# Ordering of one-hot rebuilds on VectorE against the table look-ups on TensorE in a raw-semaphore recommender kernel

A Trainium2 kernel in raw Bass, reviewed for correctness before it was run.

## The reference

~~~python
import numpy as np
import jax
import jax.numpy as jnp
def _softmax(x, axis=-1):
    return jax.nn.softmax(x, axis=axis)
def _gelu(x):
    return jax.nn.gelu(x, approximate=True)
def _silu(x):
    return jax.nn.silu(x)
def _sigmoid(x):
    return jax.nn.sigmoid(x)
def _layernorm(x, axis=-1, eps=1e-05):
    m = jnp.mean(x, axis=axis, keepdims=True)
    v = jnp.var(x, axis=axis, keepdims=True)
    return (x - m) / jnp.sqrt(v + eps)
def _scatter_add(tgt, idx, src, axis=0):
    return tgt.at[idx].add(src)
def _segment_sum(src, seg, n):
    return jax.ops.segment_sum(src, seg, n)
kernel_name = 'mk_rec_standalone_d1_rec_r8_69416d'
def setup_inputs(seed: int=0):
    np.random.seed(seed)
    _w = jnp.asarray
    def _rec_inputs():
        import jax
        import jax.numpy as jnp
        _rk = jax.random.key(seed)
        r_dense = -0.00338568 + 1.0005 * jax.random.normal(jax.random.fold_in(_rk, 1), (2048, 13), jnp.float32)
        r_s0 = jax.random.randint(jax.random.fold_in(_rk, 2), (2048,), 13, 999973, jnp.int32)
        r_s1 = jax.random.randint(jax.random.fold_in(_rk, 3), (2048,), 17, 199980, jnp.int32)
        r_s2 = jax.random.randint(jax.random.fold_in(_rk, 4), (2048,), 9, 99996, jnp.int32)
        r_s3 = jax.random.randint(jax.random.fold_in(_rk, 5), (2048,), 0, 375, jnp.int32)
        r_s4 = jax.random.randint(jax.random.fold_in(_rk, 6), (2048,), 0, 375, jnp.int32)
        r_s5 = jax.random.randint(jax.random.fold_in(_rk, 7), (2048,), 0, 1000, jnp.int32)
        r_s6 = jax.random.randint(jax.random.fold_in(_rk, 8), (2048,), 0, 500, jnp.int32)
        r_s7 = jax.random.randint(jax.random.fold_in(_rk, 9), (2048,), 0, 100, jnp.int32)
        return (r_dense, r_s0, r_s1, r_s2, r_s3, r_s4, r_s5, r_s6, r_s7)
    r_dense, r_s0, r_s1, r_s2, r_s3, r_s4, r_s5, r_s6, r_s7 = _rec_inputs()
    def _L0_rec_setup():
        import jax, jax.numpy as jnp
        import numpy as np
        B = 2048
        D = 64
        ND = 13
        VOCABS = [125000, 25000, 12500, 375, 375, 1000, 500, 100]
        H_IN = (len(VOCABS) + 1) * D
        key = jax.random.key(seed)
        ks = jax.random.split(key, 40)
        inp = {'dense': jax.random.normal(ks[0], (B, ND), jnp.float32)}
        for i, v in enumerate(VOCABS):
            inp[f's{i}'] = jax.random.randint(ks[1 + i], (B,), 0, v)
            inp[f'E{i}'] = jax.random.normal(ks[9 + i], (v, D), jnp.float32) * 0.01
            inp[f'w{i}'] = jax.random.normal(ks[17 + i], (v, 1), jnp.float32) * 0.01
        inp['wc0'] = jax.random.normal(ks[25], (VOCABS[3] * VOCABS[4], 1), jnp.float32) * 0.01
        inp['wc1'] = jax.random.normal(ks[26], (VOCABS[5] * VOCABS[6], 1), jnp.float32) * 0.01
        inp['Wd_deep'] = jax.random.normal(ks[27], (ND, D), jnp.float32) * 0.05
        inp['Wd_wide'] = jax.random.normal(ks[28], (ND, 1), jnp.float32) * 0.05
        inp['W1'] = jax.random.normal(ks[29], (H_IN, 512), jnp.float32) * 0.02
        inp['W2'] = jax.random.normal(ks[30], (512, 256), jnp.float32) * 0.02
        inp['W3'] = jax.random.normal(ks[31], (256, 1), jnp.float32) * 0.02
        inp['bias'] = jnp.zeros((1, 1), jnp.float32)
        return inp
    _L0_rec_all = _L0_rec_setup()
    _L0_rec_in = {k: v for k, v in _L0_rec_all.items() if k in ('E0', 'E1', 'E2', 'E3', 'E4', 'E5', 'E6', 'E7', 'w0', 'w1', 'w2', 'w3', 'w4', 'w5', 'w6', 'w7', 'wc0', 'wc1', 'Wd_deep', 'Wd_wide', 'W1', 'W2', 'W3', 'bias')}
    del _L0_rec_all
    return {'r_dense': r_dense, 'r_s0': r_s0, 'r_s1': r_s1, 'r_s2': r_s2, 'r_s3': r_s3, 'r_s4': r_s4, 'r_s5': r_s5, 'r_s6': r_s6, 'r_s7': r_s7, 'L0_rec_E0': _L0_rec_in['E0'], 'L0_rec_E1': _L0_rec_in['E1'], 'L0_rec_E2': _L0_rec_in['E2'], 'L0_rec_E3': _L0_rec_in['E3'], 'L0_rec_E4': _L0_rec_in['E4'], 'L0_rec_E5': _L0_rec_in['E5'], 'L0_rec_E6': _L0_rec_in['E6'], 'L0_rec_E7': _L0_rec_in['E7'], 'L0_rec_w0': _L0_rec_in['w0'], 'L0_rec_w1': _L0_rec_in['w1'], 'L0_rec_w2': _L0_rec_in['w2'], 'L0_rec_w3': _L0_rec_in['w3'], 'L0_rec_w4': _L0_rec_in['w4'], 'L0_rec_w5': _L0_rec_in['w5'], 'L0_rec_w6': _L0_rec_in['w6'], 'L0_rec_w7': _L0_rec_in['w7'], 'L0_rec_wc0': _L0_rec_in['wc0'], 'L0_rec_wc1': _L0_rec_in['wc1'], 'L0_rec_Wd_deep': _L0_rec_in['Wd_deep'], 'L0_rec_Wd_wide': _L0_rec_in['Wd_wide'], 'L0_rec_W1': _L0_rec_in['W1'], 'L0_rec_W2': _L0_rec_in['W2'], 'L0_rec_W3': _L0_rec_in['W3'], 'L0_rec_bias': _L0_rec_in['bias']}
def reference(r_dense, r_s0, r_s1, r_s2, r_s3, r_s4, r_s5, r_s6, r_s7, L0_rec_E0, L0_rec_E1, L0_rec_E2, L0_rec_E3, L0_rec_E4, L0_rec_E5, L0_rec_E6, L0_rec_E7, L0_rec_w0, L0_rec_w1, L0_rec_w2, L0_rec_w3, L0_rec_w4, L0_rec_w5, L0_rec_w6, L0_rec_w7, L0_rec_wc0, L0_rec_wc1, L0_rec_Wd_deep, L0_rec_Wd_wide, L0_rec_W1, L0_rec_W2, L0_rec_W3, L0_rec_bias):
    import jax
    import jax.numpy as jnp
    def _L0_rec_ref(dense, s0, s1, s2, s3, s4, s5, s6, s7, E0, E1, E2, E3, E4, E5, E6, E7, w0, w1, w2, w3, w4, w5, w6, w7, wc0, wc1, Wd_deep, Wd_wide, W1, W2, W3, bias):
        import jax, jax.numpy as jnp
        import numpy as np
        B = 2048
        D = 64
        ND = 13
        VOCABS = [125000, 25000, 12500, 375, 375, 1000, 500, 100]
        H_IN = (len(VOCABS) + 1) * D
        S = [s0, s1, s2, s3, s4, s5, s6, s7]
        E = [E0, E1, E2, E3, E4, E5, E6, E7]
        w = [w0, w1, w2, w3, w4, w5, w6, w7]
        wide = dense @ Wd_wide
        for si, wi in zip(S, w):
            wide = wide + wi[si]
        wide = wide + wc0[S[3] * VOCABS[4] + S[4]]
        wide = wide + wc1[S[5] * VOCABS[6] + S[6]]
        deep_in = jnp.concatenate([dense @ Wd_deep] + [Ei[si] for Ei, si in zip(E, S)], axis=1)
        h = jax.nn.relu(deep_in @ W1)
        h = jax.nn.relu(h @ W2)
        deep = h @ W3
        return bias + deep + wide
    y = _L0_rec_ref(r_dense, r_s0, r_s1, r_s2, r_s3, r_s4, r_s5, r_s6, r_s7, L0_rec_E0, L0_rec_E1, L0_rec_E2, L0_rec_E3, L0_rec_E4, L0_rec_E5, L0_rec_E6, L0_rec_E7, L0_rec_w0, L0_rec_w1, L0_rec_w2, L0_rec_w3, L0_rec_w4, L0_rec_w5, L0_rec_w6, L0_rec_w7, L0_rec_wc0, L0_rec_wc1, L0_rec_Wd_deep, L0_rec_Wd_wide, L0_rec_W1, L0_rec_W2, L0_rec_W3, L0_rec_bias)
    return y
_drawn_inputs = setup_inputs
def setup_inputs(seed=0):
    import zlib
    import numpy as np
    out = dict(_drawn_inputs(seed))
    spreads = {}
    factors = {'L0_rec_E0': 8.0,
     'L0_rec_E1': 8.0,
     'L0_rec_E2': 8.0,
     'L0_rec_E3': 8.0,
     'L0_rec_E4': 8.0,
     'L0_rec_E5': 8.0,
     'L0_rec_E6': 8.0,
     'L0_rec_E7': 8.0,
     'L0_rec_Wd_deep': 7.114,
     'L0_rec_W1': 5.509,
     'L0_rec_W2': 5.635,
     'L0_rec_W3': 5.254,
     'L0_rec_w0': 22.994,
     'L0_rec_w1': 7.08,
     'L0_rec_w2': 8.0,
     'L0_rec_w3': 8.0,
     'L0_rec_w4': 8.0,
     'L0_rec_w5': 8.0,
     'L0_rec_w6': 8.0,
     'L0_rec_w7': 8.0,
     'L0_rec_wc0': 8.0,
     'L0_rec_wc1': 8.0}
    for name, (base, spread) in spreads.items():
        noise = np.random.default_rng([zlib.crc32(name.encode()), seed]).standard_normal(out[name].shape)
        drawn = base * np.exp(spread * noise) if base else spread * noise
        out[name] = jnp.asarray(drawn.astype(out[name].dtype))
    for name, factor in factors.items():
        out[name] = (out[name] * factor).astype(out[name].dtype)
    return out
~~~

## The kernel before

This version failed with a data race:

~~~text
RaceCondition: Single-core race (core 0)
WRITE(onehot) without proper synchronization with prior op READ(onehot) which is PE instruction #201, but this WRITE is only synchronized with PE instructions through #192.
Prior Instruction I-1101 :  PE Matmult wait:S[io_dve]>=3 out=[dt.float32@io_ps1_set:[[512, 32], [1, 512]]] in=[dt.bfloat16@onehot_set+1:[[19456, 128], [2, 512]], dt.bfloat16@look_w_parts_set:[[608, 128], [1, 32]]] start_tensor_calc=True stop_tensor_calc=False tile_size=(128, 32) tile_position=(0, 0) 
Current Instruction I-681 : DVE TensorScalarPtr wait:S[onehot_used]>=2 out=[dt.float32r@onehot_set:[[9728, 128], [1, 512]]] in=[dt.float16@idx_bc_set+1024:[[10240, 128], [1, 512]], dt.float32@row_id_set:[[8, 128], [1, 1]]] op0=AluOpType.is_equal reverse0=False op1=AluOpType.bypass reverse1=False apply_transpose=False is_tensor_scalar_addr=False is_scalar_tensor_tensor=False is_tensor_tensor_scan=False negate_second_output=False  update:S[onehot_ready]++1
~~~

~~~python
import numpy as np
import concourse.bass as bass
from concourse import mybir
from contextlib import ExitStack
P = 128
BATCH = 2048
D = 64
ND = 13
VOCABS = [125000, 25000, 12500, 375, 375, 1000, 500, 100]
H1, H2 = 512, 256
GATHERED = [0, 1, 2]
LOOKED_UP = [3, 4, 6, 7, 5]
FIELDS = GATHERED + LOOKED_UP
NG, NL, NF = len(GATHERED), len(LOOKED_UP), len(FIELDS)
ROW = D + 1
CROSSES = [(3, 4), (5, 6)]
NX = len(CROSSES)
SPLIT = 3
TILES = BATCH // P
BLOCK = 512
BT = BLOCK // P
BLOCKS = BATCH // BLOCK
CHUNKS = [-(-VOCABS[f] // P) for f in LOOKED_UP]
CHUNK0 = [sum(CHUNKS[:i]) for i in range(NL)]
NCH = sum(CHUNKS)
CA = CHUNK0[2]
WCOLS = 32
PAIRS = [(0, 1), (2, 5), (3, 4), (6, 7)]
KB = len(PAIRS)
HOME = [next((g, p.index(f)) for g, p in enumerate(PAIRS) if f in p) for f in LOOKED_UP]
W1_ORDER = [2, 3, 0, 1]
M1, M2 = H1 // P, H2 // P
NROWS = SPLIT * SPLIT * ND
DFOLD = 8
IDX_ROWS = NL * TILES
WARM_UP = 6
IO_ORDER = [("spread", 0, i) for i in range(NL)] + [("look", 0, i) for i in range(NL)]
IO_ORDER += [("wide", 0, 0), ("turn", 0, 0), ("turn", 0, 1)]
for _b in range(1, BLOCKS):
    IO_ORDER += [("turn", _b, 0)] + [("look", _b, i) for i in range(NL)] + [("wide", _b, 0), ("turn", _b, 1)]
IO_AT = {use: k for k, use in enumerate(IO_ORDER)}
IO_BANKS = 2
ACT_OPS = {"spread": 1, "look": 2, "wide": 1, "turn": 1}
DVE_OPS = {"spread": 0, "look": 0, "wide": 0, "turn": 1}
def act_count(k):
    return sum(ACT_OPS[use[0]] for use in IO_ORDER[:k + 1])
def dve_count(k):
    return sum(DVE_OPS[use[0]] for use in IO_ORDER[:k + 1])
def program(nc, index, index_rows, dense_t, big, small, small_w, wc, wd_rep_t, wd_wide, w1, w2, w3, bias, out):
    f32, bf16, f16, i32 = mybir.dt.float32, mybir.dt.bfloat16, mybir.dt.float16, mybir.dt.int32
    f32r = mybir.dt.float32r
    ALU, ACT, AX = mybir.AluOpType, mybir.ActivationFunctionType, mybir.AxisListType
    dense_dram = nc.dram_tensor("dense_dram", (SPLIT, ND, BATCH), bf16, kind="Internal").ap()
    idx_dram = nc.dram_tensor("idx_dram", (NL, BATCH), f16, kind="Internal").ap()
    with ExitStack() as ctx:
        def sb(name, shape, dt):
            return ctx.enter_context(nc.sbuf_tensor(name, shape, dt))
        def pb(name, shape):
            return ctx.enter_context(nc.psum_tensor(name, shape, f32))
        def sem(name):
            return ctx.enter_context(nc.semaphore(name))
        idx_raw = sb("idx_raw", [P, NF, TILES], i32)
        idx_pair = sb("idx_pair", [P, NX, TILES], f32)
        idx_wrap = sb("idx_wrap", [P, NF + NX, TILES], f32)
        idx_sum = sb("idx_sum", [P, NF + NX, TILES], f32)
        vocab = sb("vocab", [P, NF + NX, TILES], f32)
        vocab_last = sb("vocab_last", [P, NF + NX, TILES], f32)
        idx_gather = sb("idx_gather", [P, NG, TILES], i32)
        idx_cross = sb("idx_cross", [P, NX, TILES], i32)
        idx_look = sb("idx_look", [P, NL, BT], f16)
        row_raw = sb("row_raw", [IDX_ROWS, P], i32)
        row_wrap = sb("row_wrap", [IDX_ROWS, P], f32)
        row_sum = sb("row_sum", [IDX_ROWS, P], f32)
        row_idx = sb("row_idx", [IDX_ROWS, P], f16)
        row_size = sb("row_size", [P, 1], f32)
        row_vocab = sb("row_vocab", [P, 1], f32)
        row_last = sb("row_last", [P, 1], f32)
        idx_bc = sb("idx_bc", [P, NL, BATCH], f16)
        zero = sb("zero", [P, P], f32)
        zero16 = sb("zero16", [P, BLOCK], bf16)
        ident = sb("ident", [P, P], f32)
        ident16 = sb("ident16", [P, P], f16)
        row_id = sb("row_id", [P, max(CHUNKS)], f32)
        table = sb("table", [P, NCH, D], f32)
        table_hl = sb("table_hl", [P, NCH, 2 * D], f32r)
        look_w = sb("look_w", [P, NCH], f32)
        look_w_rest = sb("look_w_rest", [P, NCH], f32)
        look_w_parts = sb("look_w_parts", [P, NCH, WCOLS], bf16)
        onehot = sb("onehot", [P, NCH, BLOCK], f32r)
        dense_sb = sb("dense_sb", [ND * DFOLD, BATCH // DFOLD], f32)
        dense_parts = sb("dense_parts", [ND * DFOLD, SPLIT, BATCH // DFOLD], bf16)
        dense_stack = sb("dense_stack", [NROWS, BATCH], bf16)
        wd_rep = sb("wd_rep", [D, NROWS], f32)
        take_rest = sb("take_rest", [NROWS, SPLIT - 1], f32)
        w1d_sb = sb("w1d_sb", [D, H1], f32)
        wdense = sb("wdense", [NROWS, H1 + 1], f32)
        wdense_parts = sb("wdense_parts", [NROWS, SPLIT - 1, H1 + 1], bf16)
        wdense_stack = sb("wdense_stack", [NROWS, H1 + 1], bf16)
        w1_sb = sb("w1_sb", [P, KB, H1], f32)
        w1_hi = sb("w1_hi", [P, KB, H1], f32r)
        w1_lo = sb("w1_lo", [P, KB, H1], f32r)
        w2_sb = sb("w2_sb", [P, M1, H2], f32)
        w2_hi = sb("w2_hi", [P, M1, H2], f32r)
        w2_lo = sb("w2_lo", [P, M1, H2], f32r)
        w3_sb = sb("w3_sb", [P, M2], f32)
        bias_sb = sb("bias_sb", [P, 1], f32)
        x_pair = sb("x_pair", [P, TILES, 2 * ROW], f32)
        x_two = sb("x_two", [P, TILES, ROW], f32)
        xt_hi = [sb(f"xt_hi{h}", [P, KB, BLOCK], f32r) for h in range(2)]
        xt_lo = [sb(f"xt_lo{h}", [P, KB, BLOCK], f32r) for h in range(2)]
        h1_hi = sb("h1_hi", [P, M1, BLOCK], f32r)
        h1_lo = sb("h1_lo", [P, M1, BLOCK], f32r)
        h2 = sb("h2", [P, M2, BLOCK], f32)
        wide_look = [sb(f"wide_look{h}", [P, BLOCK], f32) for h in range(2)]
        h2_first = sb("h2_first", [P, BLOCK], f32)
        h2_w3 = sb("h2_w3", [P, BLOCK], f32)
        ones = sb("ones", [P, 1], f32)
        wide = sb("wide", [P, TILES], f32)
        wide_rows = sb("wide_rows", [P, TILES], f32)
        cross = sb("cross", [P, NX, TILES], f32)
        wide_dense = sb("wide_dense", [P, TILES], f32)
        wide_bias = sb("wide_bias", [P, TILES], f32)
        wide_deep = sb("wide_deep", [P, TILES], f32)
        result = sb("result", [P, TILES], f32)
        io_ps = [pb(f"io_ps{k}", [P, BLOCK]) for k in range(IO_BANKS)]
        l1_ps = [pb(f"l1_ps{m}", [P, BLOCK]) for m in range(M1)]
        l2_ps = pb("l2_ps", [P, BLOCK])
        deep_ps = pb("deep_ps", [P, 2, TILES])
        index_loaded = sem("index_loaded")
        rows_loaded = sem("rows_loaded")
        table_loaded = [sem(f"table_loaded{k}") for k in range(2)]
        look_w_loaded = sem("look_w_loaded")
        dense_loaded = sem("dense_loaded")
        wd_loaded = sem("wd_loaded")
        wide_weight_loaded = sem("wide_weight_loaded")
        w1_loaded = [sem(f"w1_loaded{g}") for g in range(KB)]
        w2_loaded = sem("w2_loaded")
        w3_loaded = sem("w3_loaded")
        bias_loaded = sem("bias_loaded")
        take_rest_ready = sem("take_rest_ready")
        ones_ready = sem("ones_ready")
        zero_ready = sem("zero_ready")
        warm_up_ready = sem("warm_up_ready")
        ident_ready = sem("ident_ready")
        row_id_ready = sem("row_id_ready")
        row_size_ready = sem("row_size_ready")
        row_vocab_ready = sem("row_vocab_ready")
        vocab_ready = sem("vocab_ready")
        look_index_ready = sem("look_index_ready")
        gather_index_ready = sem("gather_index_ready")
        cross_index_ready = sem("cross_index_ready")
        row_index_ready = sem("row_index_ready")
        row_index_stored = sem("row_index_stored")
        index_spread = [sem(f"index_spread{b}") for b in range(BLOCKS)]
        wdense_done, wdense_copied = sem("wdense_done"), sem("wdense_copied")
        table_high, table_low = sem("table_high"), sem("table_low")
        look_w_zeroed, look_w_ready = sem("look_w_zeroed"), sem("look_w_ready")
        dense_rounded, dense_rest, dense_last = sem("dense_rounded"), sem("dense_rest"), sem("dense_last")
        wdense_rounded, wdense_rest, wdense_last = sem("wdense_rounded"), sem("wdense_rest"), sem("wdense_last")
        dense_stored = sem("dense_stored")
        dense_stacked = sem("dense_stacked")
        w1_high, w1_low = sem("w1_high"), sem("w1_low")
        w2_high, w2_low = sem("w2_high"), sem("w2_low")
        rows_gathered = [[sem(f"rows_gathered{b}_{k}") for k in range(2)] for b in range(BLOCKS)]
        cross_gathered = [sem(f"cross_gathered{c}") for c in range(NX)]
        onehot_ready = sem("onehot_ready")
        onehot_used = sem("onehot_used")
        io_full = sem("io_full")
        io_act = sem("io_act")
        io_dve = sem("io_dve")
        l1_done, l1_high, l1_low = sem("l1_done"), sem("l1_high"), sem("l1_low")
        l2_done, h2_ready = sem("l2_done"), sem("h2_ready")
        dense_wide_done = sem("dense_wide_done")
        h2_used = sem("h2_used")
        deep_done = sem("deep_done")
        vector_step = sem("vector_step")
        result_ready = sem("result_ready")
        result_stored = sem("result_stored")
        def halves(b, m):
            return (0, 1) if (b, m) == (BLOCKS - 1, M2 - 1) else (None,)
        def samples(half):
            return slice(0, BLOCK) if half is None else slice(half * BLOCK // 2, (half + 1) * BLOCK // 2)
        def l2_bank(half):
            return l2_ps if half is None else l1_ps[half]
        def io_bank(use):
            return io_ps[IO_AT[use] % IO_BANKS]
        block = ctx.enter_context(nc.Block())
        @block.sync
        def _(sp):
            sp.dma_start(idx_raw[:], index).then_inc(index_loaded, 16)
            sp.dma_start(row_raw[:], index_rows).then_inc(rows_loaded, 16)
            sp.dma_start(table[:, CA:], small[:, CA:]).then_inc(table_loaded[1], 16)
            sp.dma_start(look_w[:], small_w).then_inc(look_w_loaded, 16)
            sp.dma_start(wd_rep[:], wd_rep_t).then_inc(wd_loaded, 16)
            sp.dma_start(w1d_sb[:], w1[0:D, :]).then_inc(wd_loaded, 16)
            sp.dma_start(dense_sb[:], dense_t.rearrange("k (b n) -> (k b) n", b=DFOLD)).then_inc(dense_loaded, 16)
            sp.wait_ge(row_index_ready, 1)
            sp.dma_start(idx_dram.rearrange("f (t p) -> (f t) p", p=P), row_idx[:]).then_inc(row_index_stored, 16)
            sp.dma_start(wdense[:, H1:H1 + 1], wd_wide).then_inc(wide_weight_loaded, 16)
            for g in (0, 1):
                sp.dma_start(w1_sb[:, g, :], w1[D + g * P:D + (g + 1) * P, :]).then_inc(w1_loaded[g], 16)
            sp.wait_ge(row_index_stored, 16)
            for b in range(1, BLOCKS):
                s = slice(b * BLOCK, (b + 1) * BLOCK)
                sp.dma_start(idx_bc[:, :, s], idx_dram[:, s].unsqueeze(0).to_broadcast([P, NL, BLOCK]))\
                  .then_inc(index_spread[b], 16)
            sp.dma_start(w2_sb[:], w2.rearrange("(k p) n -> p k n", p=P)).then_inc(w2_loaded, 16)
            sp.dma_start(w3_sb[:], w3).then_inc(w3_loaded, 16)
            sp.dma_start(bias_sb[:], bias.to_broadcast([P, 1])).then_inc(bias_loaded, 16)
            sp.wait_ge(dense_last, 1)
            sp.dma_start(dense_dram.rearrange("s k (b n) -> (k b) s n", b=DFOLD), dense_parts[:])\
              .then_inc(dense_stored, 16)
            sp.wait_ge(dense_stored, 16)
            for b in range(SPLIT):
                r = b * SPLIT * ND
                sp.dma_start(dense_stack[r:r + SPLIT * ND, :], dense_dram.rearrange("s k n -> (s k) n"))\
                  .then_inc(dense_stacked, 16)
            sp.wait_ge(result_ready, 1)
            sp.dma_start(out, result[:]).then_inc(result_stored, 16)
            sp.wait_ge(result_stored, 16)
        @block.gpsimd
        def _(pool):
            nc.gpsimd.memset(zero[:], 0.0).then_inc(zero_ready, 1)
            nc.gpsimd.iota(row_id[:], pattern=[[P, max(CHUNKS)]], base=0, channel_multiplier=1,
                           allow_small_or_imprecise_dtypes=True).then_inc(row_id_ready, 1)
            pool.wait_ge(zero_ready, 1)
            for m in (ident16, ident):
                nc.gpsimd.affine_select(out=m[:], in_=zero[:], compare_op=ALU.not_equal, fill=1.0, base=0,
                                        pattern=[[-1, P]], channel_multiplier=1).then_inc(ident_ready, 1)
            pool.wait_ge(ident_ready, 2)
            for lo, hi, v in ((0, 32, VOCABS[3]), (32, 64, VOCABS[6]), (64, 128, VOCABS[5])):
                nc.gpsimd.memset(row_size[lo:hi, :], float(v)).then_inc(row_size_ready, 1)
            pool.wait_ge(row_size_ready, 3)
            nc.gpsimd.tensor_copy(row_vocab[:], row_size[:]).then_inc(row_size_ready, 1)
            pool.wait_ge(row_size_ready, 4)
            nc.gpsimd.affine_select(out=row_vocab[32:64, :], in_=row_size[32:64, :], compare_op=ALU.is_gt,
                                    fill=float(VOCABS[7]), base=TILES, pattern=[[0, 1]],
                                    channel_multiplier=-1).then_inc(row_size_ready, 1)
            pool.wait_ge(row_size_ready, 5)
            nc.gpsimd.tensor_scalar(row_last[:], row_vocab[:], 1.0, None, ALU.subtract).then_inc(row_vocab_ready, 1)
            pool.wait_ge(row_vocab_ready, 1)
            nc.gpsimd.memset(ones[:], 1.0).then_inc(ones_ready, 1)
            pool.wait_ge(gather_index_ready, 1)
            for b in range(BLOCKS):
                for t in range(b * BT, (b + 1) * BT):
                    for g in (0, 1):
                        nc.gpsimd.indirect_dma_start(
                            out=x_pair[:, t, g * ROW:(g + 1) * ROW], out_offset=None, in_=big[g],
                            in_offset=bass.IndirectOffsetOnAxis(ap=idx_gather[:, g, t:t + 1], axis=0),
                        ).then_inc(rows_gathered[b][0], 16)
                for t in range(b * BT, (b + 1) * BT):
                    nc.gpsimd.indirect_dma_start(
                        out=x_two[:, t, :], out_offset=None, in_=big[2],
                        in_offset=bass.IndirectOffsetOnAxis(ap=idx_gather[:, 2, t:t + 1], axis=0),
                    ).then_inc(rows_gathered[b][1], 16)
            pool.wait_ge(cross_index_ready, 1)
            for c in range(NX):
                for t in range(TILES):
                    nc.gpsimd.indirect_dma_start(
                        out=cross[:, c, t:t + 1], out_offset=None, in_=wc[c],
                        in_offset=bass.IndirectOffsetOnAxis(ap=idx_cross[:, c, t:t + 1], axis=0),
                    ).then_inc(cross_gathered[c], 16)
        @block.scalar
        def _(act):
            def copy_spread(i):
                act.wait_ge(io_full, IO_AT["spread", 0, i] + 1)
                nc.scalar.copy(idx_bc[:, i, 0:BLOCK], io_bank(("spread", 0, i))[:]).then_inc(io_act, 1)
            def looked(b, i):
                g, half = HOME[i]
                bank, to = io_bank(("look", b, i)), slice(half * D, (half + 1) * D)
                act.wait_ge(io_full, IO_AT["look", b, i] + 1)
                nc.scalar.copy(xt_hi[b % 2][to, g, :], bank[0:D, :]).then_inc(io_act, 1)
                nc.scalar.copy(xt_lo[b % 2][to, g, :], bank[D:2 * D, :]).then_inc(io_act, 1)
            def wide_looked(b):
                act.wait_ge(io_full, IO_AT["wide", b, 0] + 1)
                if b >= 2:
                    act.wait_ge(h2_used, (b - 2) * M2 + 1)
                nc.scalar.copy(wide_look[b % 2][:], io_bank(("wide", b, 0))[:]).then_inc(io_act, 1)
            def turned_hi(b, g):
                use, n = ("turn", b, g), P if g == 0 else D
                act.wait_ge(io_full, IO_AT[use] + 1)
                nc.scalar.copy(xt_hi[b % 2][0:n, g, :], io_bank(use)[0:n, :]).then_inc(io_act, 1)
            def relu1(b, m):
                act.wait_ge(l1_done, b * M1 + m + 1)
                nc.scalar.activation(h1_hi[:, m, :], l1_ps[m][:], ACT.Relu).then_inc(l1_high, 1)
            def relu2(b, m):
                if b > 0:
                    act.wait_ge(h2_used, (b - 1) * M2 + m + 1)
                for half in halves(b, m):
                    act.wait_ge(l2_done, b * M2 + m + 1 + (half == 1))
                    s = samples(half)
                    nc.scalar.activation(h2[:, m, s], l2_bank(half)[:, s], ACT.Relu).then_inc(h2_ready, 1)
            def weight_high(g):
                act.wait_ge(w1_loaded[g], 16)
                nc.scalar.copy(w1_hi[:, g, :], w1_sb[:, g, :]).then_inc(w1_high, 1)
            act.dma_start(table[:, 0:CA], small[:, 0:CA]).then_inc(table_loaded[0], 16)
            for g in (2, 3):
                act.dma_start(w1_sb[:, g, :], w1[D + g * P:D + (g + 1) * P, :]).then_inc(w1_loaded[g], 16)
            act.wait_ge(table_loaded[0], 16)
            nc.scalar.copy(table_hl[:, 0:CA, 0:D], table[:, 0:CA]).then_inc(table_high, 1)
            for i in range(3):
                copy_spread(i)
            weight_high(2)
            copy_spread(3)
            copy_spread(4)
            act.wait_ge(table_loaded[1], 16)
            nc.scalar.copy(table_hl[:, CA:, 0:D], table[:, CA:]).then_inc(table_high, 1)
            looked(0, 0)
            looked(0, 1)
            weight_high(3)
            act.wait_ge(dense_loaded, 16)
            nc.scalar.copy(dense_parts[:, 0, :], dense_sb[:]).then_inc(dense_rounded, 1)
            act.wait_ge(wdense_done, 1)
            nc.scalar.copy(wdense[:, 0:H1], l2_ps[0:NROWS, :]).then_inc(wdense_copied, 1)
            looked(0, 2)
            looked(0, 3)
            act.wait_ge(dense_rest, 1)
            nc.scalar.copy(dense_parts[:, 1, :], dense_sb[:]).then_inc(dense_rounded, 1)
            act.wait_ge(wdense_copied, 1)
            act.wait_ge(wide_weight_loaded, 16)
            nc.scalar.copy(wdense_parts[:, 0, :], wdense[:]).then_inc(wdense_rounded, 1)
            weight_high(0)
            weight_high(1)
            act.wait_ge(wdense_rest, 1)
            nc.scalar.copy(wdense_parts[:, 1, :], wdense[:]).then_inc(wdense_rounded, 1)
            looked(0, 4)
            wide_looked(0)
            turned_hi(0, 0)
            act.wait_ge(w2_loaded, 16)
            nc.scalar.copy(w2_hi[:], w2_sb[:]).then_inc(w2_high, 1)
            turned_hi(0, 1)
            for b in range(BLOCKS):
                for m in range(M1):
                    relu1(b, m)
                if b + 1 < BLOCKS:
                    turned_hi(b + 1, 0)
                    looked(b + 1, 0)
                    looked(b + 1, 1)
                relu2(b, 0)
                if b + 1 < BLOCKS:
                    looked(b + 1, 2)
                    looked(b + 1, 3)
                relu2(b, 1)
                if b + 1 < BLOCKS:
                    looked(b + 1, 4)
                    wide_looked(b + 1)
                    turned_hi(b + 1, 1)
        @block.vector
        def _(dve):
            steps = [0]
            def step(ins):
                steps[0] += 1
                ins.then_inc(vector_step, 1)
                dve.wait_ge(vector_step, steps[0])
            nc.vector.memset(zero16[:], 0.0).then_inc(warm_up_ready, 1)
            sizes = [VOCABS[f] for f in FIELDS] + [VOCABS[a] * VOCABS[b] for a, b in CROSSES]
            for k, v in enumerate(sizes):
                nc.vector.memset(vocab[:, k, :], float(v)).then_inc(vocab_ready, 1)
                nc.vector.memset(vocab_last[:, k, :], float(v - 1)).then_inc(vocab_ready, 1)
            def index_sum(src, lo, hi):
                step(nc.vector.scalar_tensor_tensor(out=idx_wrap[:, lo:hi], in0=src, scalar=0.0,
                                                    in1=vocab[:, lo:hi], op0=ALU.is_lt, op1=ALU.mult))
                step(nc.vector.tensor_tensor(idx_sum[:, lo:hi], idx_wrap[:, lo:hi], src, ALU.add))
            def index_clip(dst, lo, hi, tiles, ready):
                nc.vector.scalar_tensor_tensor(out=dst[:], in0=idx_sum[:, lo:hi, 0:tiles], scalar=0.0,
                                               in1=vocab_last[:, lo:hi, 0:tiles], op0=ALU.max,
                                               op1=ALU.min).then_inc(ready, 1)
            def build_onehot(b, i, chunks=None):
                every = range(CHUNKS[i]) if chunks is None else chunks
                if every[0] == 0:
                    if b == 0:
                        dve.wait_ge(io_act, act_count(IO_AT["spread", 0, i]))
                    elif i == 0:
                        dve.wait_ge(index_spread[b], 16)
                        dve.wait_ge(onehot_used, b)
                for c in every:
                    nc.vector.tensor_scalar(
                        onehot[:, CHUNK0[i] + c, :], idx_bc[:, i, b * BLOCK:(b + 1) * BLOCK], row_id[:, c:c + 1],
                        None, ALU.is_equal).then_inc(onehot_ready, 1)
            def weight_low(dst, src, hi, ready, count, done):
                dve.wait_ge(ready, count)
                nc.vector.tensor_tensor(dst, src, hi.bitcast(f32), ALU.subtract).then_inc(done, 1)
            def w1_low_part(q):
                g = W1_ORDER[q]
                weight_low(w1_lo[:, g, :], w1_sb[:, g, :], w1_hi[:, g, :], w1_high, q + 1, w1_low)
            def turned_lo(b, g):
                use, n = ("turn", b, g), P if g == 0 else D
                dve.wait_ge(io_act, act_count(IO_AT[use]))
                nc.vector.tensor_tensor(xt_lo[b % 2][0:n, g, :], io_bank(use)[0:n, :],
                                        xt_hi[b % 2][0:n, g, :].bitcast(f32), ALU.subtract).then_inc(io_dve, 1)
            def relu_lo(b, m):
                dve.wait_ge(l1_high, b * M1 + m + 1)
                nc.vector.scalar_tensor_tensor(out=h1_lo[:, m, :], in0=l1_ps[m][:], scalar=0.0,
                                               in1=h1_hi[:, m, :].bitcast(f32), op0=ALU.max,
                                               op1=ALU.subtract).then_inc(l1_low, 1)
            def weigh_first(b):
                if b == 0:
                    dve.wait_ge(w3_loaded, 16)
                dve.wait_ge(io_act, act_count(IO_AT["wide", b, 0]))
                dve.wait_ge(h2_ready, b * M2 + 1)
                nc.vector.scalar_tensor_tensor(out=h2_first[:], in0=h2[:, 0, :], scalar=w3_sb[:, 0:1],
                                               in1=wide_look[b % 2][:], op0=ALU.mult, op1=ALU.add)\
                    .then_inc(h2_used, 1)
            def weigh_second(b):
                dve.wait_ge(h2_used, b * M2 + 1)
                if b > 0:
                    dve.wait_ge(deep_done, b)
                for half in halves(b, 1):
                    dve.wait_ge(h2_ready, b * M2 + 2 + (half == 1))
                    s = samples(half)
                    nc.vector.scalar_tensor_tensor(out=h2_w3[:, s], in0=h2[:, 1, s], scalar=w3_sb[:, 1:2],
                                                   in1=h2_first[:, s], op0=ALU.mult, op1=ALU.add)\
                        .then_inc(h2_used, 1)
            dve.wait_ge(index_loaded, 16)
            dve.wait_ge(vocab_ready, 2 * len(sizes))
            index_sum(idx_raw[:], 0, NF)
            index_clip(idx_look, NG, NF, BT, look_index_ready)
            index_clip(idx_gather, 0, NG, TILES, gather_index_ready)
            nc.vector.memset(look_w_parts[:], 0.0).then_inc(look_w_zeroed, 1)
            dve.wait_ge(table_high, 1)
            nc.vector.tensor_tensor(table_hl[:, 0:CA, D:], table[:, 0:CA], table_hl[:, 0:CA, 0:D].bitcast(f32),
                                    ALU.subtract).then_inc(table_low, 1)
            dve.wait_ge(row_id_ready, 1)
            build_onehot(0, 0)
            dve.wait_ge(rows_loaded, 16)
            dve.wait_ge(row_vocab_ready, 1)
            step(nc.vector.tensor_scalar(row_wrap[:], row_raw[:], 0.0, row_vocab[0:IDX_ROWS, 0:1], ALU.is_lt, ALU.mult))
            build_onehot(0, 1)
            step(nc.vector.tensor_tensor(row_sum[:], row_wrap[:], row_raw[:], ALU.add))
            nc.vector.tensor_scalar(row_idx[:], row_sum[:], 0.0, row_last[0:IDX_ROWS, 0:1], ALU.max, ALU.min)\
                .then_inc(row_index_ready, 1)
            build_onehot(0, 2)
            w1_low_part(0)
            build_onehot(0, 3)
            dve.wait_ge(table_high, 2)
            nc.vector.tensor_tensor(table_hl[:, CA:, D:], table[:, CA:], table_hl[:, CA:, 0:D].bitcast(f32),
                                    ALU.subtract).then_inc(table_low, 1)
            build_onehot(0, 4, range(0, 3))
            dve.wait_ge(dense_rounded, 1)
            nc.vector.tensor_tensor(dense_sb[:], dense_sb[:], dense_parts[:, 0, :], ALU.subtract).then_inc(dense_rest, 1)
            w1_low_part(1)
            build_onehot(0, 4, range(3, CHUNKS[4]))
            dve.wait_ge(dense_rounded, 2)
            dve.wait_ge(dense_rest, 1)
            nc.vector.tensor_tensor(dense_parts[:, 2, :], dense_sb[:], dense_parts[:, 1, :], ALU.subtract)\
                .then_inc(dense_last, 1)
            dve.wait_ge(look_w_loaded, 16)
            dve.wait_ge(look_w_zeroed, 1)
            step(nc.vector.tensor_copy(look_w_parts[:, :, 0], look_w[:]))
            step(nc.vector.tensor_tensor(look_w_rest[:], look_w[:], look_w_parts[:, :, 0], ALU.subtract))
            step(nc.vector.tensor_copy(look_w_parts[:, :, 1], look_w_rest[:]))
            nc.vector.tensor_tensor(look_w_parts[:, :, 2], look_w_rest[:], look_w_parts[:, :, 1], ALU.subtract)\
                .then_inc(look_w_ready, 1)
            for part in range(1, SPLIT):
                nc.vector.tensor_scalar(take_rest[:, part - 1:part], row_id[0:NROWS, 0:1], float(part * SPLIT * ND), -1.0,
                                        ALU.is_ge, ALU.mult).then_inc(take_rest_ready, 1)
            dve.wait_ge(wdense_rounded, 1)
            dve.wait_ge(take_rest_ready, SPLIT - 1)
            nc.vector.scalar_tensor_tensor(out=wdense[:], in0=wdense_parts[:, 0, :], scalar=take_rest[:, 0:1],
                                           in1=wdense[:], op0=ALU.mult, op1=ALU.add).then_inc(wdense_rest, 1)
            w1_low_part(2)
            w1_low_part(3)
            dve.wait_ge(wdense_rounded, 2)
            dve.wait_ge(wdense_rest, 1)
            nc.vector.scalar_tensor_tensor(out=wdense_stack[:], in0=wdense_parts[:, 1, :], scalar=take_rest[:, 1:2],
                                           in1=wdense[:], op0=ALU.mult, op1=ALU.add).then_inc(wdense_last, 1)
            turned_lo(0, 0)
            for i in range(4):
                build_onehot(1, i)
            weight_low(w2_lo[:], w2_sb[:], w2_hi[:], w2_high, 1, w2_low)
            build_onehot(1, 4, range(0, 3))
            turned_lo(0, 1)
            build_onehot(1, 4, range(3, CHUNKS[4]))
            for c, (a, b) in enumerate(CROSSES):
                ins = nc.vector.scalar_tensor_tensor(
                    out=idx_pair[:, c, :], in0=idx_raw[:, FIELDS.index(a), :], scalar=float(VOCABS[b]),
                    in1=idx_raw[:, FIELDS.index(b), :], op0=ALU.mult, op1=ALU.add)
            step(ins)
            index_sum(idx_pair[:], NF, NF + NX)
            index_clip(idx_cross, NF, NF + NX, TILES, cross_index_ready)
            for b in range(BLOCKS):
                for m in range(M1):
                    relu_lo(b, m)
                if b + 1 < BLOCKS:
                    turned_lo(b + 1, 0)
                if b + 1 < BLOCKS:
                    weigh_first(b)
                    weigh_second(b)
                if b + 2 < BLOCKS:
                    for i in range(4):
                        build_onehot(b + 2, i)
                    build_onehot(b + 2, 4, range(0, 3))
                if b + 1 < BLOCKS:
                    turned_lo(b + 1, 1)
                if b + 2 < BLOCKS:
                    build_onehot(b + 2, 4, range(3, CHUNKS[4]))
            for b in range(BLOCKS):
                dve.wait_ge(rows_gathered[b][0], 16 * 2 * BT)
                dve.wait_ge(rows_gathered[b][1], 16 * BT)
            step(nc.vector.tensor_reduce(wide[:], x_pair[:, :, 0:2 * ROW:2 * ROW - 1], AX.X, ALU.add))
            step(nc.vector.tensor_tensor(wide_rows[:], wide[:], x_two[:, :, D], ALU.add))
            dve.wait_ge(dense_wide_done, 1)
            step(nc.vector.tensor_tensor(wide_dense[:], wide_rows[:], deep_ps[:, 1, :], ALU.add))
            dve.wait_ge(bias_loaded, 16)
            dve.wait_ge(cross_gathered[0], 16 * TILES)
            step(nc.vector.scalar_tensor_tensor(out=wide_bias[:], in0=cross[:, 0, :], scalar=bias_sb[:, 0:1],
                                                in1=wide_dense[:], op0=ALU.add, op1=ALU.add))
            weigh_first(BLOCKS - 1)
            weigh_second(BLOCKS - 1)
            dve.wait_ge(deep_done, BLOCKS + 1)
            step(nc.vector.tensor_tensor(wide_deep[:], wide_bias[:], deep_ps[:, 0, :], ALU.add))
            dve.wait_ge(cross_gathered[1], 16 * TILES)
            nc.vector.tensor_tensor(result[:], wide_deep[:], cross[:, 1, :], ALU.add).then_inc(result_ready, 1)
        @block.tensor
        def _(pe):
            def io_free(use):
                k = IO_AT[use]
                if k >= IO_BANKS:
                    pe.wait_ge(io_act, act_count(k - IO_BANKS))
                    if dve_count(k - IO_BANKS):
                        pe.wait_ge(io_dve, dve_count(k - IO_BANKS))
            def spread_index(i):
                use = ("spread", 0, i)
                io_free(use)
                for s in range(BT):
                    last = nc.tensor.matmul(io_bank(use)[:, s * P:(s + 1) * P],
                                            idx_look[:, i, s:s + 1].to_broadcast([P, P]), ident16[:],
                                            start=True, stop=True)
                last.then_inc(io_full, 1)
            def look_up(b, i):
                use = ("look", b, i)
                io_free(use)
                if b == 0 and i in (0, 2):
                    pe.wait_ge(table_low, 1 + (i == 2))
                for c in range(CHUNK0[i], CHUNK0[i] + CHUNKS[i]):
                    pe.wait_ge(onehot_ready, b * NCH + c + 1)
                    last = nc.tensor.matmul(io_bank(use)[:], table_hl[:, c, :], onehot[:, c, :],
                                            start=c == CHUNK0[i], stop=c == CHUNK0[i] + CHUNKS[i] - 1)
                last.then_inc(io_full, 1)
            def look_up_wide(b):
                use, groups = ("wide", b, 0), P // WCOLS
                io_free(use)
                if b == 0:
                    pe.wait_ge(look_w_ready, 1)
                for c in range(NCH):
                    at = c % groups * WCOLS
                    last = nc.tensor.matmul(io_bank(use)[at:at + WCOLS, :], look_w_parts[:, c, :],
                                            onehot[:, c, :].bitcast(bf16)[:, 1::2],
                                            start=c < groups, stop=c >= NCH - groups)
                last.then_inc(io_full, 1)
                nc.tensor.nop().then_inc(onehot_used, 1)
            def turn(b, g):
                use = ("turn", b, g)
                pe.wait_ge(rows_gathered[b][g], 16 * BT * (2 - g))
                io_free(use)
                for s in range(BT):
                    t = b * BT + s
                    rows = x_pair[:, t, 1:1 + 2 * D] if g == 0 else x_two[:, t, :]
                    n = rows.shape[-1]
                    last = nc.tensor.transpose(io_bank(use)[0:n, s * P:(s + 1) * P], rows, ident[:])
                last.then_inc(io_full, 1)
            def product(dst, w_hi, w_lo, a_hi, a_lo, start, stop):
                nc.tensor.matmul(dst, w_hi, a_hi, start=start, stop=False)
                nc.tensor.matmul(dst, w_hi, a_lo, start=False, stop=False)
                return nc.tensor.matmul(dst, w_lo, a_hi, start=False, stop=stop)
            def layer1(b, g):
                if g == 2:
                    pe.wait_ge(io_act, act_count(IO_AT["look", b, 1]))
                elif g == 3:
                    pe.wait_ge(io_act, act_count(IO_AT["look", b, 3]))
                else:
                    pe.wait_ge(io_dve, dve_count(IO_AT["turn", b, g]))
                if g == 1:
                    pe.wait_ge(io_act, act_count(IO_AT["look", b, 4]))
                if b == 0:
                    pe.wait_ge(w1_low, W1_ORDER.index(g) + 1)
                for m in range(M1):
                    c = slice(m * P, (m + 1) * P)
                    if g == 2 and b > 0:
                        pe.wait_ge(l1_low, (b - 1) * M1 + m + 1)
                    last = product(l1_ps[m][:], w1_hi[:, g, c], w1_lo[:, g, c], xt_hi[b % 2][:, g, :],
                                   xt_lo[b % 2][:, g, :], g == 2, g == 1)
                    if g == 1:
                        last.then_inc(l1_done, 1)
            def dense(b):
                if b == 0:
                    pe.wait_ge(wdense_last, 1)
                    pe.wait_ge(dense_stacked, 16 * SPLIT)
                for m in range(M1):
                    nc.tensor.matmul(l1_ps[m][:], wdense_stack[:, m * P:(m + 1) * P],
                                     dense_stack[:, b * BLOCK:(b + 1) * BLOCK], start=False, stop=False)
            def layer2(b, m, half=None):
                if half is None:
                    if b == 0 and m == 0:
                        pe.wait_ge(w2_low, 1)
                        pe.wait_ge(wdense_copied, 1)
                    if b or m:
                        pe.wait_ge(h2_ready, b * M2 + m)
                else:
                    pe.wait_ge(l1_low, b * M1 + half + 1)
                c, s = slice(m * P, (m + 1) * P), samples(half)
                for k in range(M1):
                    if m == 0:
                        pe.wait_ge(l1_low, b * M1 + k + 1)
                    last = product(l2_bank(half)[:, s], w2_hi[:, k, c], w2_lo[:, k, c], h1_hi[:, k, s],
                                   h1_lo[:, k, s], k == 0, k == M1 - 1)
                last.then_inc(l2_done, 1)
            def layer3(b, half=None):
                pe.wait_ge(h2_used, (b + 1) * M2 + (half == 1))
                if b == 0:
                    pe.wait_ge(ones_ready, 1)
                s = samples(half)
                for at in range(s.start, s.stop, P):
                    t = b * BT + at // P
                    last = nc.tensor.matmul(deep_ps[:, 0, t:t + 1], h2_w3[:, at:at + P], ones[:],
                                            start=True, stop=True)
                last.then_inc(deep_done, 1)
            pe.wait_ge(warm_up_ready, 1)
            for _ in range(WARM_UP):
                nc.tensor.matmul(l2_ps[:], zero16[:, 0:P], zero16[:], start=True, stop=True)
            pe.wait_ge(ident_ready, 2)
            pe.wait_ge(look_index_ready, 1)
            for i in range(NL):
                spread_index(i)
            look_up(0, 0)
            look_up(0, 1)
            pe.wait_ge(wd_loaded, 32)
            nc.tensor.matmul(l2_ps[0:NROWS, :], wd_rep[:], w1d_sb[:], start=True, stop=True).then_inc(wdense_done, 1)
            look_up(0, 2)
            look_up(0, 3)
            layer1(0, 2)
            look_up(0, 4)
            layer1(0, 3)
            look_up_wide(0)
            turn(0, 0)
            layer1(0, 0)
            dense(0)
            for t in range(TILES):
                last = nc.tensor.matmul(deep_ps[:, 1, t:t + 1], dense_stack[:, t * P:(t + 1) * P],
                                        wdense_stack[:, H1:H1 + 1], start=True, stop=True)
            last.then_inc(dense_wide_done, 1)
            turn(0, 1)
            layer1(0, 1)
            for b in range(BLOCKS - 1):
                turn(b + 1, 0)
                look_up(b + 1, 0)
                look_up(b + 1, 1)
                layer2(b, 0)
                look_up(b + 1, 2)
                look_up(b + 1, 3)
                layer1(b + 1, 2)
                layer2(b, 1)
                look_up(b + 1, 4)
                look_up_wide(b + 1)
                layer1(b + 1, 3)
                layer3(b)
                dense(b + 1)
                layer1(b + 1, 0)
                turn(b + 1, 1)
                layer1(b + 1, 1)
            layer2(BLOCKS - 1, 0)
            for half in range(2):
                layer2(BLOCKS - 1, 1, half)
            for half in range(2):
                layer3(BLOCKS - 1, half)
def kernel(**inputs):
    import concourse.bacc as bacc
    from concourse.bass_utils import run_bass_kernel_spmd
    a = {k: np.ascontiguousarray(v) for k, v in inputs.items()}
    rows = {}
    for k, f in enumerate(GATHERED):
        row = [a[f"L0_rec_w{f}"], a[f"L0_rec_E{f}"]]
        rows[f] = np.concatenate(row if k == 0 else row[::-1], axis=1)
    index = np.stack([a[f"r_s{f}"].reshape(TILES, P) for f in FIELDS])
    def padded(name, f):
        return np.pad(a[f"L0_rec_{name}{f}"], ((0, -VOCABS[f] % P), (0, 0)))
    small = np.concatenate([padded("E", f) for f in LOOKED_UP])
    small_w = np.concatenate([padded("w", f) for f in LOOKED_UP])
    order = [f for pair in PAIRS for f in pair]
    w1 = a["L0_rec_W1"].reshape(1 + NF, D, H1)[[0] + [1 + f for f in order]].reshape(-1, H1)
    arrays = {
        "index": index.transpose(2, 0, 1),
        "index_rows": index[NG:].reshape(IDX_ROWS, P),
        "dense_t": a["r_dense"].T,
        "small": small.reshape(NCH, P, D).transpose(1, 0, 2),
        "small_w": small_w.reshape(NCH, P).T,
        "wd_rep_t": np.tile(a["L0_rec_Wd_deep"].T, (1, SPLIT * SPLIT)),
        "wd_wide": np.tile(a["L0_rec_Wd_wide"], (SPLIT * SPLIT, 1)),
        "w1": w1,
        "w2": a["L0_rec_W2"],
        "w3": a["L0_rec_W3"].reshape(M2, P).T,
        "bias": a["L0_rec_bias"],
    }
    for f in GATHERED:
        arrays[f"rows{f}"] = rows[f]
    for c in range(NX):
        arrays[f"wc{c}"] = a[f"L0_rec_wc{c}"]
    arrays = {f"in_{k}_dram": np.ascontiguousarray(v) for k, v in arrays.items()}
    nc = bacc.Bacc("TRN2", target_bir_lowering=False, num_devices=1)
    ap = {k: nc.dram_tensor(k, v.shape, mybir.dt.from_np(v.dtype), kind="ExternalInput").ap()
          for k, v in arrays.items()}
    out = nc.dram_tensor("out_dram", (P, TILES), mybir.dt.float32, kind="ExternalOutput").ap()
    def one(name):
        return ap[f"in_{name}_dram"]
    program(nc, one("index"), one("index_rows"), one("dense_t"), [one(f"rows{f}") for f in GATHERED], one("small"),
            one("small_w"), [one(f"wc{c}") for c in range(NX)], one("wd_rep_t"), one("wd_wide"), one("w1"), one("w2"),
            one("w3"), one("bias"), out)
    r = run_bass_kernel_spmd(nc, [arrays], core_ids=[0])
    return np.ascontiguousarray(r.results[0]["out_dram"].T).reshape(BATCH, 1)
~~~

## The change

The kernel looks up five small embedding tables by multiplying them with a one-hot matrix that VectorE rebuilds for each block of 512 samples. That buffer has a single copy, so a rebuild must wait until TensorE has finished the previous block's look-ups. The change drops the separate `onehot_used` semaphore, which a PE `nop` raised. VectorE now waits on `io_full`, which the last matmul of `look_up_wide` for the previous block raises on completion.

~~~diff
--- before.py
+++ after.py
@@ -163,9 +163,8 @@
         w2_high, w2_low = sem("w2_high"), sem("w2_low")
         rows_gathered = [[sem(f"rows_gathered{b}_{k}") for k in range(2)] for b in range(BLOCKS)]
         cross_gathered = [sem(f"cross_gathered{c}") for c in range(NX)]
         onehot_ready = sem("onehot_ready")
-        onehot_used = sem("onehot_used")
         io_full = sem("io_full")
         io_act = sem("io_act")
         io_dve = sem("io_dve")
         l1_done, l1_high, l1_low = sem("l1_done"), sem("l1_high"), sem("l1_low")
@@ -371,9 +370,9 @@
                     if b == 0:
                         dve.wait_ge(io_act, act_count(IO_AT["spread", 0, i]))
                     elif i == 0:
                         dve.wait_ge(index_spread[b], 16)
-                        dve.wait_ge(onehot_used, b)
+                        dve.wait_ge(io_full, IO_AT["wide", b - 1, 0] + 1)
                 for c in every:
                     nc.vector.tensor_scalar(
                         onehot[:, CHUNK0[i] + c, :], idx_bc[:, i, b * BLOCK:(b + 1) * BLOCK], row_id[:, c:c + 1],
                         None, ALU.is_equal).then_inc(onehot_ready, 1)
@@ -547,9 +546,8 @@
                     last = nc.tensor.matmul(io_bank(use)[at:at + WCOLS, :], look_w_parts[:, c, :],
                                             onehot[:, c, :].bitcast(bf16)[:, 1::2],
                                             start=c < groups, stop=c >= NCH - groups)
                 last.then_inc(io_full, 1)
-                nc.tensor.nop().then_inc(onehot_used, 1)
             def turn(b, g):
                 use = ("turn", b, g)
                 pe.wait_ge(rows_gathered[b][g], 16 * BT * (2 - g))
                 io_free(use)
~~~

## The check

The check is the build for the chip, then a run in the instruction-level simulator with its race detector on. The run must end, and the outputs must be finite and agree with the reference within bounds. The ways it can end:

A. it passes
B. a data race: two accesses to the same memory (SBUF, PSUM or DRAM) that nothing orders, a PSUM bank conflict among them
C. a semaphore race: a wait that different increments can meet, or an increment or clear that is not ordered with a wait and can change what the wait sees
D. deadlock or hang: instructions wait on each other for ever, whether the build finds the cycle, the simulator stops, or the run times out
E. NaN or inf turns up in an output or on the way
F. wrong values: finite, but they differ from the reference by more than the check allows
G. a read of memory that was never written or still holds another tile's data, or an access out of bounds
H. the build refuses the kernel: no space, an operand or instruction that the hardware rules do not allow, or a check of the builder such as low-precision accumulation
I. the chip stops the program with an error

## The review, before the run

**The reported race (`onehot`, WAR).** VectorE writes it in `build_onehot`. PE reads it in `look_up` and, last in each block, in `look_up_wide`.

The old signal was `nc.tensor.nop().then_inc(onehot_used, 1)`. The Trainium skill's PSUM page says a nop's increment fires once earlier work is dispatched, not completed. Counting PE instructions confirms this as the cause: layer2(0,1) ends at #192, look_up(1,4) is #193–200, and the wide look-up starts at #201. The nop therefore ordered nothing.

The new wait is `dve.wait_ge(io_full, IO_AT["wide", b - 1, 0] + 1)`. Its increment is `last.then_inc(io_full, 1)` on the final wide matmul (c=18). PE matmuls complete in program order, so this covers all 19 wide matmuls and every earlier `look_up`. Builds for i>0 follow on the same engine.

**Does the count name the right instruction?** The wait is correct only if PE raises `io_full` in `IO_ORDER` order.
- Block 0: spread 0–4, look 5–9, wide 10, turns 11 and 12. PE issues them in that order.
- Block b≥1: turn0, look 0–4, wide, turn1, which matches the PE loop. Wide sits at 19, 27 and 35.
- The waits are therefore 11, 20 and 28 for b=1, 2, 3. Only PE raises `io_full` and nothing clears it, so no other increment can meet a wait early.

**Deadlock.** build_onehot(b+2,0) waits for wide(b+1). That needs onehot(b+1), which is built earlier on VectorE. It also needs `io_free` of look(b+1,3), which ACT copies after relu2(b,0), and h2_ready from relu2(b,0). None of these needs later VectorE work. PE's later layer3(b) needs weigh_second(b), and layer1(b+1,0) needs turned_lo(b+1,0). Both precede the build.

**Code after the old stopping point, which that run did not reach.**
- `onehot` RAW: chunks are built 0..18 in order against `b * NCH + c + 1`. Safe.
- `xt_hi`/`xt_lo[b%2]`: ACT waits for block b's `io_full`, raised after layer1(b-2) on PE. VectorE follows through `io_act`. Safe.
- `wide_look[b%2]`: `h2_used >= (b-2)*M2+1` means weigh_first(b-2) has read it. Safe.
- I/O banks: `act_count` matches ACT's order (look adds 2). `dve_count` reaches 2b+1 and 2b+2 at the two turns. Safe.
- `l1_ps`: layer1(b,2) waits for `l1_low`, which follows `l1_high`, so both readers are done. The final layer2 halves reuse banks 0 and 1 behind l1_low 13 and 14. Safe.
- `h1_hi`/`h1_lo`: `l1_done` of block b comes after layer2(b-1,1) on PE. Safe.
- `l2_ps`: `h2_ready >= b*M2+m` covers all earlier readers. Safe.
- Tail counts: l2_done 7, 8, 9; h2_ready 7, 8, 9; h2_used 7, 8, 9; deep_done 5. Each wait agrees.
- `deep_ps`: VectorE reads row 1 after relu_lo(3), which implies layer3(2) is done. layer3(3) needs h2_used 8, after that read. No bank conflict.
- `h2_w3`: the two halves are disjoint columns, and the earlier block is guarded by `deep_done >= b`.

**Leftover names.** The declaration, wait and nop of `onehot_used` are all gone. No other line uses it.

**Numerics and layout.** Indices are wrapped and clipped, and stay exact in f32 and f16 (at most 999). The odd bf16 halves of the one-hot hold 1.0. The hi/lo splits and the nine-way dense split add up. All four 32-row groups of the wide bank are written, and `ones` sums them once. Output is t*128+p after the transpose. The change touches no values.

**Least trusted place.** The numerics, since the earlier run stopped before producing an output. One example is `affine_select` on partitions 32–64, which needs its channel index counted from the slice's start to pick 500 or 100.

A 90%, B 3%, C 1%, D 1%, E 1%, F 2%, G 0.5%, H 1%, I 0.5%.
Forecast: A

## The result

The version passed the check.

## Why

**The fault the earlier run named.** The race message pairs two accesses to `onehot`. The WRITE has `idx_bc_set+1024`, so it is the first rebuild for block 2. The READ has `onehot_set+1`, step 2 and `tile_position=(0, 0)`, so it is a first wide matmul. It writes `io_ps1` and waits for `S[io_dve]>=3`. wide(0) is use 10 (`io_ps0`); wide(1), wide(2) and wide(3) are uses 19, 27 and 35 (all `io_ps1`) and wait for `io_dve` at 3, 5 and 7, so it belongs to block 1.

The write had waited `S[onehot_used]>=2`, yet it counted as ordered only through PE #192. Counting matmuls and transposes from 1, without the nop, layer2(0,1) ends at 192. look_up(1,4) is 193–200 and wide(1) starts at 201. VectorE had already reached layer2(0,1) through `h2_ready` in `weigh_second(0)`, so the nop's increment added nothing. The Trainium skill's PSUM page gives the reason: a nop's increment can fire once earlier work is dispatched, before it completes.

**Why the fault showed at block 2 and not at block 1.** The block 1 rebuild follows `turned_lo(0, 0)` on VectorE. That waits through `io_act` for the turn copy on ACT, which waits for turn(0,0) on PE, issued after wide(0). Another chain covered the bad signal there. No such chain covers block 2: `turned_lo(1, 0)` depends on turn(1,0), which PE issues before wide(1).

**What holds now.** `dve.wait_ge(io_full, IO_AT["wide", b - 1, 0] + 1)` asks for 11, 20 and 28. PE raises `io_full` once per use, in `IO_ORDER` order, and the 20th increment sits on the last matmul of wide(1). That is an engine instruction, so its increment means completion. Matmuls complete in program order, so the other 18 wide matmuls and all earlier look-ups are done too.

**Why it does not hang.** wide(b+1) needs one-hot chunks that VectorE built earlier. It also needs its I/O bank freed by the ACT copies of look(b+1,3). ACT reaches those after relu2(b,0), which needs no VectorE step placed after the new wait.

**Small slips, all not run.**
- Without the `+1`, block 2 would wait for 19, the end of look_up(1,4), and the same race would return.
- With `b` in place of `b - 1`, VectorE would stop before building block b. PE's look-ups of block b, placed before wide(b), wait on `onehot_ready` from that build, while VectorE waits for wide(b): a deadlock.
- If PE issued a use outside `IO_ORDER`, the count could name another instruction.

**The rest of the kernel.** The diff changes no value, and the pass shows the outputs within bounds. That bears on the row sizes too. If `affine_select` had filled all of partitions 32–63 with 100, field 6 would be clipped at 99 in blocks 1 to 3.

**What stays open.** No error margin is printed. No run removes the wait altogether.

## On a chip

No run on a chip is shown. The new ordering rests on the PSUM page's rules that an increment attached to an engine instruction fires on completion and that matmuls complete in program order, so it should carry over. How exact the `float32r` products are on silicon, and how the many indirect DMAs time there, is settled by nothing shown.

## The review in hindsight

The forecast was right. Two steps decided it. The first was tying the race message to the nop by counting PE instructions to #192 and #201. The second was checking that PE raises `io_full` in `IO_ORDER` order, so that 11, 20 and 28 name the last wide matmul of the right block. The deadlock walk then closed the main new risk of a stronger wait.

One gap: the review says "The nop therefore ordered nothing" without asking why the first report came at block 2 and not at block 1. Tracing `turned_lo(0, 0)` before `build_onehot(1, 0)` answers it and supports the diagnosis. The `affine_select` doubt was a fair place to leave least trust, and the passing outputs speak against it.

## What to carry to other kernels

When a semaphore says that a buffer may be reused, check that its increment sits on the last engine instruction that reads the buffer, on a later engine instruction of the same engine, or behind a wait for one of these or a drain of that engine, and not on a trailing nop with no wait or drain before it. When a wait moves to a shared counter, list every increment in issue order, check that they all come from one engine that completes in that order, and check that the number names the intended instruction on every trip. Then walk from that instruction back through everything it needs, and make sure that none of it lies after the new wait. A wrong signal can be hidden on an early trip by another chain of waits, so check each trip separately.
